# A change to a kernel

A Trainium2 kernel in raw Bass. Each change is traced through the code before it is run; then its result is given, and at the end why.

## The inputs

From the reference program:

~~~python
kernel_name = 'mk_rec_standalone_d1_rec_r8_857b22'
~~~

The reference program's inputs, by name, type and shape:

~~~text
r_x: int32 [1024, 100]
L0_rec_W1: float32 [256, 5000]
L0_rec_b1: float32 [256]
L0_rec_W2: float32 [625, 256]
L0_rec_b2: float32 [625]
~~~

## The kernel

This version passes the check below.

~~~python
import concourse.bass as bass
import concourse.mybir as mybir
from contextlib import ExitStack
BATCH, IDS, N_IDS, D, CLASSES = 1024, 100, 5000, 256, 625
P = 128
LO = 128
LO_BITS = 7
HI = -(-N_IDS // LO)
TILE = 128
TILES = BATCH // TILE
BANK = 512
D_HALVES = D // P
CUT = min(CLASSES, BANK)
BANKS_OF_CLASSES = ((0, CUT), (CUT, CLASSES))
COUNT_SLOTS = 3
STEPS = [(burst + lo, burst + hi) for burst in range(0, TILE, 32) for lo, hi in ((0, 11), (11, 22), (22, 32))]
COUNT_STEPS = len(STEPS)
BURSTS = COUNT_STEPS // COUNT_SLOTS
FIRST_BLOCKS = [(0, 32), (32, 64), (64, 96), (96, 128)]
BLOCKS = [(0, 64), (64, 96), (96, 128)]
CHUNKS = 10
CHUNK_HI = HI // CHUNKS
WHOLE_CHUNKS = [9]
HI_BEFORE = [20, 27, 31, 35]
WARM_UP = 14
KEEP_WARM = 8
assert len(HI_BEFORE) == BURSTS and TILES % 2 == 0
assert CHUNK_HI * CHUNKS == HI and 11 * HI <= BANK
def blocks_of(t):
    return FIRST_BLOCKS if t == 0 else BLOCKS
def blocks_until(t, row):
    earlier = sum(len(blocks_of(u)) for u in range(t))
    return earlier + 1 + [lo <= row < hi for lo, hi in blocks_of(t)].index(True)
def recommender(nc, ids, w1, b1, w2, b2, out):
    f32, f32r, bf16, i32 = mybir.dt.float32, mybir.dt.float32r, mybir.dt.bfloat16, mybir.dt.int32
    ALU, ACT = mybir.AluOpType, mybir.ActivationFunctionType
    with ExitStack() as ctx:
        def sb(name, shape, dt):
            return ctx.enter_context(nc.sbuf_tensor(name, shape, dt))
        def sem(name):
            return ctx.enter_context(nc.semaphore(name))
        ids_i = sb("ids_i", [IDS, BATCH], i32)
        lows_i = sb("lows_i", [IDS, BATCH], i32)
        lows = sb("lows", [IDS, BATCH, 2], bf16)
        highs = sb("highs", [IDS, BATCH, 2], bf16)
        digit = sb("digit", [P, LO], bf16)
        hot = sb("hot", [IDS, TILE, LO + HI], bf16)
        bits = sb("bits", [P, 2, HI, TILE], f32r)
        with nc.sbuf_tensor("w1_place", [P, HI, 2, D], f32) as w1_place:
            w1_s = w1_place[:, :, 1, :]
        w_parts = sb("w_parts", [P, HI, 2, D], f32r)
        w2_s = sb("w2_s", [P, D_HALVES, CLASSES], f32)
        b1_s = sb("b1_s", [P, D_HALVES], f32)
        b2_s = sb("b2_s", [P, CLASSES], f32)
        ident = sb("ident", [P, P], f32)
        h_high = sb("h_high", [TILE, D], f32)
        h = sb("h", [TILE, D], f32)
        hT = sb("hT", [P, 2, D_HALVES, TILE], f32)
        y = sb("y", [TILE, 2, CLASSES], f32)
        counts = ctx.enter_context(nc.psum_tensor("counts", [P, COUNT_SLOTS, BANK], f32))
        digit_bank = ctx.enter_context(nc.psum_tensor("digit_bank", [P, BANK], f32))
        digit_psum = digit_bank[:, 0:LO // 2].bitcast(bf16)
        wrap_psum = digit_bank[0:IDS, TILE:2 * TILE]
        id_psum = digit_bank[0:IDS, 2 * TILE:3 * TILE].bitcast(i32)
        low_psum = digit_bank[0:IDS, 3 * TILE:4 * TILE].bitcast(i32)
        acc = ctx.enter_context(nc.psum_tensor("acc", [TILE, 2 * BANK], f32))
        fin = ctx.enter_context(nc.psum_tensor("fin", [P, 2 * BANK], f32))
        fin_last = counts[:, 0:2].rearrange("p x n -> p (x n)")
        hT_psum = [acc[:, half * BANK:half * BANK + D].rearrange("p (c b) -> p c b", c=D_HALVES)
                   for half in range(2)]
        ids_landed = [sem(f"ids_landed{n}") for n in range(2)]
        small_landed = sem("small_landed")
        w_landed = [sem(f"w_landed{c}") for c in range(CHUNKS)]
        const_made = sem("const_made")
        vec_chain = sem("vec_chain")
        digit_in_psum = sem("digit_in_psum")
        digits_int = sem("digits_int")
        lows_first = sem("lows_first")
        highs_first = sem("highs_first")
        digits_ready = sem("digits_ready")
        w_high_ready = sem("w_high_ready")
        w_low_ready = sem("w_low_ready")
        w1_used = sem("w1_used")
        hot_ready = sem("hot_ready")
        counted = sem("counted")
        bits_ready = sem("bits_ready")
        acc_ready = sem("acc_ready")
        h_high_ready = sem("h_high_ready")
        h_ready = sem("h_ready")
        hT_in_psum = sem("hT_in_psum")
        hT_ready = sem("hT_ready")
        fin_ready = sem("fin_ready")
        y_ready = sem("y_ready")
        y_stored = [sem(f"y_stored{half}") for half in range(2)]
        pieces = [(0, TILE), (TILE, BATCH)]
        def rows_of(t):
            return slice(t * TILE, (t + 1) * TILE)
        def chunk(c):
            return slice(c * CHUNK_HI, (c + 1) * CHUNK_HI)
        def widen(copy, to, ints, t):
            return copy(to[:, rows_of(t), :], ints.unsqueeze(2).broadcast_to([IDS, TILE, 2]))
        block = ctx.enter_context(nc.Block())
        @block.sync
        def _(sp):
            for c in range(CHUNKS):
                if c in (0, 4):
                    lo, hi = pieces[c // 4]
                    sp.dma_start(ids_i[:, lo:hi], ids[:, lo:hi]).then_inc(ids_landed[c // 4], 16)
                sp.dma_start(w1_s[:, chunk(c), :], w1[:, chunk(c), :]).then_inc(w_landed[c], 16)
            sp.dma_start(w2_s[:, :, :], w2).then_inc(small_landed, 16)
            sp.dma_start(b1_s[:, :], b1).then_inc(small_landed, 16)
            sp.dma_start(b2_s[:, :], b2.broadcast_to([P, CLASSES])).then_inc(small_landed, 16)
            def store(t, lo=0, hi=CLASSES):
                sp.dma_start(out[rows_of(t), lo:hi], y[:, t % 2, lo:hi]).then_inc(y_stored[t % 2], 16)
            for t in range(TILES - 1):
                sp.wait_ge(y_ready, t + 1)
                store(t)
            sp.wait_ge(y_ready, TILES)
            store(TILES - 1, 0, CUT)
            sp.wait_ge(y_ready, TILES + 1)
            store(TILES - 1, CUT, CLASSES)
            sp.wait_ge(y_stored[0], 16 * (TILES // 2))
            sp.wait_ge(y_stored[1], 16 * (TILES // 2 + 1))
        @block.gpsimd
        def _(pool):
            nc.gpsimd.iota(digit[:, :], pattern=[[1, LO]], base=0, channel_multiplier=0,
                           allow_small_or_imprecise_dtypes=True).then_inc(const_made, 1)
            nc.gpsimd.memset(ident[:, :], 0.0).then_inc(const_made, 1)
            pool.wait_ge(const_made, 2)
            nc.gpsimd.affine_select(out=ident[:, :], in_=ident[:, :], compare_op=ALU.not_equal, fill=1.0,
                                    base=0, pattern=[[-1, P]], channel_multiplier=1).then_inc(const_made, 1)
            def split_low(c):
                pool.wait_ge(w_high_ready, c + 1)
                if c in WHOLE_CHUNKS:
                    pool.wait_ge(w1_used, WHOLE_CHUNKS.index(c) + 1)
                nc.gpsimd.tensor_tensor(w_parts[:, chunk(c), 1, :], w1_s[:, chunk(c), :],
                                        w_parts[:, chunk(c), 0, :].bitcast(f32), ALU.subtract)\
                    .then_inc(w_low_ready, 1)
            pool.wait_ge(lows_first, 1)
            for c in range(CHUNKS):
                split_low(c)
        @block.vector
        def _(dve):
            def cut(t, wrap, x_new, low, high):
                x = ids_i[:, rows_of(t)]
                if t > 0:
                    dve.wait_ge(digits_int, t)
                nc.vector.tensor_scalar(wrap, x, 0.0, float(N_IDS + 1), ALU.is_lt, ALU.mult).then_inc(vec_chain, 1)
                dve.wait_ge(vec_chain, 3 * t + 1)
                nc.vector.tensor_tensor(x_new, x, wrap, ALU.add).then_inc(vec_chain, 1)
                dve.wait_ge(vec_chain, 3 * t + 2)
                nc.vector.tensor_scalar(low, x_new, LO - 1, None, ALU.bitwise_and).then_inc(vec_chain, 1)
                nc.vector.tensor_scalar(high, x_new, LO_BITS, None, ALU.arith_shift_right).then_inc(digits_int, 1)
            def cut_past_gpsimd(t):
                cut(t, wrap_psum, id_psum, lows_i[:, rows_of(t)], ids_i[:, rows_of(t)])
            def one_hot(t, n):
                lo, hi = blocks_of(t)[n]
                if t > 0:
                    if n == 0 and t > 2:
                        dve.wait_ge(digits_ready, t - 2)
                    dve.wait_ge(counted, (t - 1) * COUNT_STEPS + hi // 32 * COUNT_SLOTS)
                rows = slice(t * TILE + lo, t * TILE + hi)
                for digits, at, width in ((lows, 0, LO), (highs, LO, HI)):
                    if t == 0 and n == 0 and digits is highs:
                        dve.wait_ge(highs_first, 1)
                    last = nc.vector.tensor_tensor(
                        hot[:, lo:hi, at:at + width].rearrange("m b (v w) -> m b v w", w=2),
                        digits[:, rows, :].unsqueeze(2).broadcast_to([IDS, hi - lo, width // 2, 2]),
                        digit_psum[0:IDS, 0:width].rearrange("m (v w) -> m v w", w=2).unsqueeze(1)
                        .broadcast_to([IDS, hi - lo, width // 2, 2]), ALU.is_equal)
                last.then_inc(hot_ready, 1)
            def add_halves(t):
                half = t % 2
                dve.wait_ge(h_high_ready, t + 1)
                if t > 0:
                    dve.wait_ge(hT_in_psum, t)
                nc.vector.tensor_tensor(h[:, :], acc[:, half * BANK + D:half * BANK + 2 * D], h_high[:, :], ALU.add)\
                    .then_inc(h_ready, 1)
            def finish(t):
                dve.wait_ge(fin_ready, t + 1)
                if t >= 2:
                    dve.wait_ge(y_stored[t % 2], (t // 2) * 16)
                nc.vector.tensor_tensor(y[:, t % 2, :], fin[:, 0:CLASSES], b2_s[:, :], ALU.add)\
                    .then_inc(y_ready, 1)
            dve.wait_ge(const_made, 1)
            nc.vector.tensor_copy(digit_bank[:, 0:LO // 2].bitcast(i32), digit[:, :].bitcast(i32))\
                .then_inc(digit_in_psum, 1)
            dve.wait_ge(ids_landed[0], 16)
            first_low, first_high = lows_i[:, rows_of(0)], ids_i[:, rows_of(0)]
            cut(0, first_low.bitcast(f32), first_high, first_low, first_high)
            dve.wait_ge(digit_in_psum, 1)
            dve.wait_ge(vec_chain, 3)
            widen(nc.vector.tensor_copy, lows, first_low, 0).then_inc(lows_first, 1)
            dve.wait_ge(lows_first, 1)
            for n in range(len(FIRST_BLOCKS)):
                one_hot(0, n)
            dve.wait_ge(ids_landed[1], 16)
            for t in range(1, 3):
                cut(t, wrap_psum, id_psum, low_psum, id_psum)
                dve.wait_ge(vec_chain, 3 * t + 3)
                widen(nc.vector.tensor_copy, lows, low_psum, t).then_inc(lows_first, 1)
                dve.wait_ge(digits_int, t + 1)
                widen(nc.vector.tensor_copy, highs, id_psum, t).then_inc(highs_first, 1)
                dve.wait_ge(lows_first, t + 1)
                dve.wait_ge(highs_first, t + 1)
                if t == 1:
                    for n in range(len(BLOCKS)):
                        one_hot(1, n)
            dve.wait_ge(small_landed, 3 * 16)
            for t in range(TILES - 1):
                if t + 2 < TILES:
                    one_hot(t + 2, 0)
                add_halves(t)
                if t + 3 < TILES:
                    cut_past_gpsimd(t + 3)
                if t + 2 < TILES:
                    one_hot(t + 2, 1)
                    one_hot(t + 2, 2)
                    finish(t)
            add_halves(TILES - 1)
            finish(TILES - 2)
            dve.wait_ge(y_stored[1], (TILES // 2 - 1) * 16)
            for part, (lo, hi) in enumerate(BANKS_OF_CLASSES):
                dve.wait_ge(fin_ready, TILES + part)
                nc.vector.tensor_tensor(y[:, 1, lo:hi], fin_last[:, lo:hi], b2_s[:, lo:hi], ALU.add)\
                    .then_inc(y_ready, 1)
        @block.scalar
        def _(act):
            def widen_tile(t):
                act.wait_ge(digits_int, t + 1)
                copy = lambda to, ints: nc.scalar.activation(to, ints, ACT.Copy)
                if t > 0:
                    widen(copy, lows, lows_i[:, rows_of(t)], t)
                widen(copy, highs, ids_i[:, rows_of(t)], t).then_inc(highs_first if t == 0 else digits_ready, 1)
            def split_high(c):
                act.wait_ge(w_landed[c], 16)
                nc.scalar.activation(w_parts[:, chunk(c), 0, :], w1_s[:, chunk(c), :], ACT.Copy)\
                    .then_inc(w_high_ready, 1)
            def to_bits(t, step):
                lo, hi = STEPS[step]
                act.wait_ge(counted, t * COUNT_STEPS + step + 1)
                if step == 0 and t >= 2:
                    act.wait_ge(acc_ready, t - 1)
                nc.scalar.activation(
                    bits[:, t % 2, :, lo:hi],
                    counts[:, step % COUNT_SLOTS, 0:(hi - lo) * HI].rearrange("p (b k) -> p k b", k=HI),
                    ACT.Sign).then_inc(bits_ready, 1)
            def take_high(t):
                act.wait_ge(acc_ready, t + 1)
                if t > 0:
                    act.wait_ge(h_ready, t)
                nc.scalar.activation(h_high[:, :], acc[:, t % 2 * BANK:t % 2 * BANK + D], ACT.Copy)\
                    .then_inc(h_high_ready, 1)
            def take_hT(t):
                act.wait_ge(hT_in_psum, t + 1)
                for c in range(D_HALVES):
                    last = nc.scalar.activation(hT[:, t % 2, c, :], hT_psum[t % 2][:, c, :], ACT.Identity,
                                                bias=b1_s[:, c:c + 1])
                last.then_inc(hT_ready, 1)
            def burst_to_bits(t, burst):
                for step in range(burst * COUNT_SLOTS, (burst + 1) * COUNT_SLOTS):
                    to_bits(t, step)
            widen_tile(0)
            split_high(0)
            burst_to_bits(0, 0)
            split_high(1)
            split_high(2)
            burst_to_bits(0, 1)
            split_high(3)
            burst_to_bits(0, 2)
            split_high(4)
            burst_to_bits(0, 3)
            for c in range(5, CHUNKS):
                split_high(c)
            for burst in range(BURSTS):
                burst_to_bits(1, burst)
            act.wait_ge(small_landed, 3 * 16)
            for t in range(TILES):
                take_high(t)
                for burst in range(BURSTS):
                    if t + 2 < TILES:
                        burst_to_bits(t + 2, burst)
                    if burst == 0:
                        take_hT(t)
                    if burst == 1 and t + 3 < TILES:
                        widen_tile(t + 3)
        @block.tensor
        def _(pe):
            def count(t, burst):
                pe.wait_ge(hot_ready, blocks_until(t, burst * 32 + 31))
                for step in range(burst * COUNT_SLOTS, (burst + 1) * COUNT_SLOTS):
                    if t * COUNT_STEPS + step >= COUNT_SLOTS:
                        pe.wait_ge(bits_ready, t * COUNT_STEPS + step - COUNT_SLOTS + 1)
                    lo, hi = STEPS[step]
                    for r in range(lo, hi):
                        last = nc.tensor.matmul(counts[:, step % COUNT_SLOTS, (r - lo) * HI:(r - lo + 1) * HI],
                                                hot[:, r, 0:LO], hot[:, r, LO:LO + HI], start=True, stop=True)
                    last.then_inc(counted, 1)
            def keep_warm(times):
                for _ in range(times):
                    nc.tensor.matmul(fin[:, 0:P], ident[:, :], ident[:, :], start=True, stop=True)
            def first_layer(t, lo, hi):
                half = t % 2
                if lo == 0:
                    pe.wait_ge(bits_ready, (t + 1) * COUNT_STEPS)
                    if t >= 2:
                        pe.wait_ge(h_ready, t - 1)
                for k in range(lo, hi):
                    if t == 1 and k % CHUNK_HI == 0:
                        pe.wait_ge(w_low_ready, k // CHUNK_HI + 1)
                    last = nc.tensor.matmul(acc[:, half * BANK:(half + 1) * BANK], bits[:, half, k, :],
                                            w_parts[:, k].rearrange("p x d -> p (x d)"),
                                            start=(k == 0), stop=(k == HI - 1))
                if hi == HI:
                    last.then_inc(acc_ready, 1)
            def first_tile(c, last_one=False):
                for k in range(c * CHUNK_HI, (c + 1) * CHUNK_HI):
                    if c in WHOLE_CHUNKS:
                        if k % CHUNK_HI == 0:
                            pe.wait_ge(w_landed[c], 16)
                        last = nc.tensor.matmul(acc[:, 0:D], bits[:, 0, k, :].bitcast(f32), w1_s[:, k, :],
                                                start=False, stop=False)
                    else:
                        if k % CHUNK_HI == 0:
                            pe.wait_ge(w_low_ready, c + 1)
                        last = nc.tensor.matmul(acc[:, 0:BANK], bits[:, 0, k, :],
                                                w_parts[:, k].rearrange("p x d -> p (x d)"), start=(k == 0),
                                                stop=(last_one and (k + 1) % CHUNK_HI == 0))
                if c in WHOLE_CHUNKS:
                    last.then_inc(w1_used, 1)
                elif last_one:
                    last.then_inc(acc_ready, 1)
            def transpose_h(t):
                pe.wait_ge(h_ready, t + 1)
                for c in range(D_HALVES):
                    last = nc.tensor.transpose(hT_psum[t % 2][:, c, :], h[:, c * P:(c + 1) * P], ident[:, :])
                last.then_inc(hT_in_psum, 1)
            def products(to, t, part, c):
                lo, hi = BANKS_OF_CLASSES[part]
                return nc.tensor.matmul(to[:, lo:hi], hT[:, t % 2, c, :], w2_s[:, c, lo:hi],
                                        start=(c == 0), stop=(c == D_HALVES - 1))
            def second_layer(t):
                pe.wait_ge(hT_ready, t + 1)
                if t > 0:
                    pe.wait_ge(y_ready, t)
                for part in range(2):
                    for c in range(D_HALVES):
                        last = products(fin, t, part, c)
                last.then_inc(fin_ready, 1)
            pe.wait_ge(const_made, 3)
            keep_warm(WARM_UP)
            for burst in range(BURSTS):
                count(0, burst)
                if burst < BURSTS - 1:
                    keep_warm(KEEP_WARM)
            pe.wait_ge(bits_ready, COUNT_STEPS)
            for c in range(6):
                first_tile(c)
            count(1, 0)
            first_tile(9)
            count(1, 1)
            first_tile(6)
            count(1, 2)
            first_tile(7)
            count(1, 3)
            first_tile(8, last_one=True)
            pe.wait_ge(small_landed, 3 * 16)
            for t in range(TILES - 2):
                done = 0
                for n, before in enumerate(HI_BEFORE):
                    first_layer(t + 1, done, before)
                    done = before
                    if n == 1:
                        second_layer(t)
                    count(t + 2, n)
                    if n == 0:
                        transpose_h(t)
                first_layer(t + 1, done, HI)
            t = TILES - 2
            first_layer(t + 1, 0, HI_BEFORE[1])
            transpose_h(t)
            first_layer(t + 1, HI_BEFORE[1], HI)
            pe.wait_ge(hT_ready, TILES - 1)
            pe.wait_ge(y_ready, TILES - 2)
            products(fin, t, 1, 0)
            products(fin, t, 1, 1)
            products(fin, t, 0, 0)
            transpose_h(TILES - 1)
            products(fin, t, 0, 1).then_inc(fin_ready, 1)
            pe.wait_ge(hT_ready, TILES)
            for part in range(2):
                products(fin_last, TILES - 1, part, 0)
                products(fin_last, TILES - 1, part, 1).then_inc(fin_ready, 1)
def kernel(r_x, L0_rec_W1, L0_rec_b1, L0_rec_W2, L0_rec_b2):
    import numpy as np
    import concourse.bacc as bacc
    from concourse.bass_utils import run_bass_kernel_spmd
    w1 = np.zeros((HI * LO, D), np.float32)
    w1[:N_IDS] = np.asarray(L0_rec_W1).T
    arrays = {
        "ids": np.ascontiguousarray(np.asarray(r_x).T),
        "w1": np.ascontiguousarray(w1.reshape(HI, LO, D).transpose(1, 0, 2)),
        "b1": np.ascontiguousarray(np.asarray(L0_rec_b1).reshape(D_HALVES, P).T),
        "w2": np.ascontiguousarray(np.asarray(L0_rec_W2).T.reshape(D_HALVES, P, CLASSES).transpose(1, 0, 2)),
        "b2": np.ascontiguousarray(np.asarray(L0_rec_b2).reshape(1, CLASSES)),
    }
    nc = bacc.Bacc("TRN2", target_bir_lowering=False, num_devices=1)
    drams = [nc.dram_tensor(name, a.shape, mybir.dt.from_np(a.dtype), kind="ExternalInput").ap()
             for name, a in arrays.items()]
    out = nc.dram_tensor("out", (BATCH, CLASSES), mybir.dt.float32, kind="ExternalOutput").ap()
    recommender(nc, *drams, out)
    return run_bass_kernel_spmd(nc, [arrays], core_ids=[0]).results[0]["out"]
~~~

## The check

Each version is built for the chip and then run in the instruction-level simulator with its race detector on. The run must end, and the outputs must be finite and agree with the reference within bounds. A version can fail by a data race, a semaphore race, a deadlock, NaN or inf, wrong values, a read of memory that it has not written, or a refusal by the build. The simulator fills memory that was never written with NaN and refuses most reads of bytes that still belong to an earlier tile.

## Change 1, to the kernel above

~~~diff
--- before.py
+++ after.py
@@ -22,6 +22,8 @@
 CHUNK_HI = HI // CHUNKS
 WHOLE_CHUNKS = [9]
 HI_BEFORE = [20, 27, 31, 35]
+LEFT = N_IDS - (HI - 1) * LO
+LEFT_TILES = range(1, TILES - 1)
 WARM_UP = 14
 KEEP_WARM = 8
 assert len(HI_BEFORE) == BURSTS and TILES % 2 == 0
@@ -54,6 +56,10 @@
         b2_s = sb("b2_s", [P, CLASSES], f32)
         ident = sb("ident", [P, P], f32)
         h_high = sb("h_high", [TILE, D], f32)
+        w_left = sb("w_left", [TILE, LEFT, D], f32)
+        left_bits = sb("left_bits", [TILE, 2, LEFT], f32)
+        left_term = sb("left_term", [TILE, D], f32)
+        left_sum = sb("left_sum", [TILE, D], f32)
         h = sb("h", [TILE, D], f32)
         hT = sb("hT", [P, 2, D_HALVES, TILE], f32)
         y = sb("y", [TILE, 2, CLASSES], f32)
@@ -86,6 +92,11 @@
         bits_ready = sem("bits_ready")
         acc_ready = sem("acc_ready")
         h_high_ready = sem("h_high_ready")
+        w_left_landed = sem("w_left_landed")
+        left_landed = [sem(f"left_landed{half}") for half in range(2)]
+        left_chain = sem("left_chain")
+        left_summed = sem("left_summed")
+        left_added = sem("left_added")
         h_ready = sem("h_ready")
         hT_in_psum = sem("hT_in_psum")
         hT_ready = sem("hT_ready")
@@ -110,11 +121,22 @@
             sp.dma_start(w2_s[:, :, :], w2).then_inc(small_landed, 16)
             sp.dma_start(b1_s[:, :], b1).then_inc(small_landed, 16)
             sp.dma_start(b2_s[:, :], b2.broadcast_to([P, CLASSES])).then_inc(small_landed, 16)
+            sp.dma_start(w_left[:, :, :], w1[0:LEFT, HI - 1:HI, :].rearrange("l o d -> o l d")
+                         .broadcast_to([TILE, LEFT, D])).then_inc(w_left_landed, 16)
+            def turn_left_bits(t):
+                sp.wait_ge(bits_ready, (t + 1) * COUNT_STEPS)
+                if t - 2 in LEFT_TILES:
+                    sp.wait_ge(left_summed, LEFT_TILES.index(t - 2) + 1)
+                sp.dma_start(left_bits[:, t % 2, :], bits[0:LEFT, t % 2, HI - 1, :].bitcast(f32)
+                             .rearrange("l b -> b l")).then_inc(left_landed[t % 2], 16)
             def store(t, lo=0, hi=CLASSES):
                 sp.dma_start(out[rows_of(t), lo:hi], y[:, t % 2, lo:hi]).then_inc(y_stored[t % 2], 16)
+            turn_left_bits(1)
             for t in range(TILES - 1):
                 sp.wait_ge(y_ready, t + 1)
                 store(t)
+                if t + 2 in LEFT_TILES:
+                    turn_left_bits(t + 2)
             sp.wait_ge(y_ready, TILES)
             store(TILES - 1, 0, CUT)
             sp.wait_ge(y_ready, TILES + 1)
@@ -139,6 +161,34 @@
             pool.wait_ge(lows_first, 1)
             for c in range(CHUNKS):
                 split_low(c)
+            def sum_left(t):
+                links = 2 * LEFT * LEFT_TILES.index(t)
+                pool.wait_ge(left_landed[t % 2], 16 * ((LEFT_TILES.index(t)) // 2 + 1))
+                if links > 0:
+                    pool.wait_ge(left_chain, links)
+                for n in range(LEFT):
+                    term = left_sum if n == 0 else left_term
+                    if n > 1:
+                        pool.wait_ge(left_chain, links + 2 * n - 1)
+                    last = nc.gpsimd.tensor_scalar(term[:, :], w_left[:, n, :], left_bits[:, t % 2, n:n + 1], None,
+                                                   ALU.mult)
+                    if n == LEFT - 1:
+                        last.then_inc(left_summed, 1)
+                        pool.wait_ge(left_summed, LEFT_TILES.index(t) + 1)
+                    else:
+                        last.then_inc(left_chain, 1)
+                        pool.wait_ge(left_chain, links + (1 if n == 0 else 2 * n))
+                    if n > 0:
+                        nc.gpsimd.tensor_tensor(left_sum[:, :], left_sum[:, :], left_term[:, :], ALU.add)\
+                            .then_inc(left_chain, 1)
+            def add_left(t):
+                pool.wait_ge(h_high_ready, t + 1)
+                pool.wait_ge(left_chain, 2 * LEFT * LEFT_TILES.index(t) + 2 * LEFT - 2)
+                nc.gpsimd.tensor_tensor(h_high[:, :], h_high[:, :], left_sum[:, :], ALU.add).then_inc(left_added, 1)
+            pool.wait_ge(w_left_landed, 16)
+            for t in LEFT_TILES:
+                sum_left(t)
+                add_left(t)
         @block.vector
         def _(dve):
             def cut(t, wrap, x_new, low, high):
@@ -171,7 +221,10 @@
                 last.then_inc(hot_ready, 1)
             def add_halves(t):
                 half = t % 2
-                dve.wait_ge(h_high_ready, t + 1)
+                if t in LEFT_TILES:
+                    dve.wait_ge(left_added, LEFT_TILES.index(t) + 1)
+                else:
+                    dve.wait_ge(h_high_ready, t + 1)
                 if t > 0:
                     dve.wait_ge(hT_in_psum, t)
                 nc.vector.tensor_tensor(h[:, :], acc[:, half * BANK + D:half * BANK + 2 * D], h_high[:, :], ALU.add)\
@@ -241,6 +294,8 @@
                 act.wait_ge(counted, t * COUNT_STEPS + step + 1)
                 if step == 0 and t >= 2:
                     act.wait_ge(acc_ready, t - 1)
+                    if t - 2 in LEFT_TILES:
+                        act.wait_ge(left_landed[t % 2], 16 * (LEFT_TILES.index(t - 2) // 2 + 1))
                 nc.scalar.activation(
                     bits[:, t % 2, :, lo:hi],
                     counts[:, step % COUNT_SLOTS, 0:(hi - lo) * HI].rearrange("p (b k) -> p k b", k=HI),
@@ -301,16 +356,17 @@
                     nc.tensor.matmul(fin[:, 0:P], ident[:, :], ident[:, :], start=True, stop=True)
             def first_layer(t, lo, hi):
                 half = t % 2
+                end = HI - 1 if t in LEFT_TILES else HI
                 if lo == 0:
                     pe.wait_ge(bits_ready, (t + 1) * COUNT_STEPS)
                     if t >= 2:
                         pe.wait_ge(h_ready, t - 1)
-                for k in range(lo, hi):
+                for k in range(lo, min(hi, end)):
                     if t == 1 and k % CHUNK_HI == 0:
                         pe.wait_ge(w_low_ready, k // CHUNK_HI + 1)
                     last = nc.tensor.matmul(acc[:, half * BANK:(half + 1) * BANK], bits[:, half, k, :],
                                             w_parts[:, k].rearrange("p x d -> p (x d)"),
-                                            start=(k == 0), stop=(k == HI - 1))
+                                            start=(k == 0), stop=(k == end - 1))
                 if hi == HI:
                     last.then_inc(acc_ready, 1)
             def first_tile(c, last_one=False):
~~~

### Trace

1. The diff in order.
- Constants: `LEFT = N_IDS - (HI - 1) * LO` and `LEFT_TILES = range(1, TILES - 1)`.
- SBUF: `w_left`, `left_bits`, `left_term`, `left_sum`.
- Semaphores: `w_left_landed`, `left_landed[0..1]`, `left_chain`, `left_summed`, `left_added`.
- SP: a broadcast load into `w_left`, and `turn_left_bits(t)`, which copies 8 partitions of `bits` into `left_bits[:, t % 2]`.
- Pool: `sum_left` and `add_left` after the ten `split_low` calls.
- DVE: `add_halves` waits on `left_added` for tiles in `LEFT_TILES`.
- ACT: `to_bits` gains a wait on `left_landed`.
- PE: `first_layer` ends at `HI - 1` for those tiles, and `stop` moves with it.

2. Numbers. HI = ceil(5000/128) = 40, so LEFT = 5000 - 4992 = 8. TILES = 8, so `LEFT_TILES` is 1..6, with indices 0..5.

3. SBUF space, per partition. The four id buffers take 16384, `digit` 256, `hot` 128·168·2 = 43008, `bits` 40960, and `w_parts` 81920 (the `w1_place` context has closed, so both share these bytes). Running sum: 182528. `w2_s` 5000, `b1_s` 8, `b2_s` 2500, `ident` 512 and `h_high` 1024 bring it to 191572. `w_left` 8192, `left_bits` 64, and `left_term` and `left_sum` 2048 give 201876. `h` 1024, `hT` 2048 and `y` 5000 give 209948. The usable space is about 208 KiB, leaving about 2,900 bytes. Rounding the odd sizes up to 32 costs about 100 bytes. It fits.

4. The `w_left` load. `w1[0:8, 39:40, :]` becomes [1, 8, 256] and is broadcast to [128, 8, 256]. It holds rows 4992..4999, the ones `k = 39` would have covered; the remaining rows of that block are zero padding. A repeated source is legal. `pool.wait_ge(w_left_landed, 16)` precedes the first read, and this DMA alone uses that semaphore.

5. The turning DMA. Is `bits[0:LEFT, t % 2, HI - 1, :].bitcast(f32).rearrange("l b -> b l")` a legal source? Its leading dim is the element step along a partition (128 of them), and its second dim steps whole partitions (8 of them). The Trainium skill's page "DMA: Bandwidth & Descriptors" says the DGE takes the partition from dim 0 only, so a later dim that steps partitions is mis-addressed, and that neuron-cc rejects the plain transposed form. That is a real suspicion of a refusal. Whether this check's build reaches that compiler test is not visible in the printed lines, so it remains open as a competing failure.

6. Order around `bits`. `turn_left_bits(1)` waits for `bits_ready` ≥ 24, so both writer bursts of tile 1 are complete. The overwriting tile is 3: `to_bits(3, 0)` waits for `left_landed[1]` ≥ 16. For tile 4, t - 2 = 2 has index 1, so parity 0 at 16. For tile 5, t - 2 = 3 has index 2, so parity 1 at 32. The totals match one DMA per tile per parity. Two DMAs of one parity are never in flight together, since `turn_left_bits(3)` needs bits of tile 3, which come after the wait on the first. This overlap is closed.

7. Overwriting `left_bits`. `turn_left_bits(3)` waits for `left_summed` ≥ 1. That increment sits on the n = 7 multiply of tile 1, and the earlier multiplies were already awaited through `left_chain`. Closed.

8. Does SP block itself? Calls: turn 1 first, then after stores 0..4 turns 2..6. Turn 2 needs `y_ready` 1, produced by `finish(0)`, which depends on tile 0's second layer and not on `left_added`. Turn 2 also needs `bits_ready` 36, produced by ACT's pass t = 0. No cycle arises there.

9. The Pool chain for tile 1, by hand. links = 0.
- n = 0: multiply into `left_sum`, chain 1, wait 1.
- n = 1: multiply into `left_term`, chain 2, wait 2; add, chain 3.
- n = 2: wait 3; multiply, chain 4, wait 4; add, chain 5.
- n = 6: wait 11; multiply, chain 12, wait 12; add, chain 13.
- n = 7: wait 13; the multiply takes the `if n == LEFT - 1` branch and increments `left_summed`, not the chain; wait `left_summed` 1; add, chain 14.

Every RAW and WAR between Q7 instructions is awaited inside the tile. `add_left(1)` waits for 0 + 16 - 2 = 14, which is met; it increments `left_added`.

10. Tile 2 on Pool. `links = 2 * LEFT * LEFT_TILES.index(t)` = 16·1 = 16. `sum_left(2)` first waits for `left_landed[0]` ≥ 16, which step 8 shows arriving. Then `if links > 0: pool.wait_ge(left_chain, links)` demands 16. What can raise the chain from 14? The only `then_inc(left_chain, 1)` lines are the non-final multiply and the add inside `sum_left`: 7 + 7 = 14 per tile. `add_left` does not touch it, and no other engine increments it. The next increment is behind this very wait in the Pool stream. The wait can never be met.

11. Consequences. `left_added` stays at 1. DVE in pass t = 2 reaches `add_halves(2)` and its wait for `left_added` ≥ 2, which never comes. So `h_ready` stays at 2, and ACT's `take_high(3)`, which needs `h_ready` 3, cannot run. PE stops at `transpose_h(2)`, which needs `h_ready` ≥ 3. SP waits for `y_ready` 3 and the stores never finish. All engines are stuck.

12. Remaining places. In `first_layer`, the last piece with done = 35 runs k = 35..38, `last` is bound, and `stop` falls on 38; tile 7 still runs to 39. `h_high` is ordered: ACT writes, Pool adds after `h_high_ready` t + 1, DVE reads after `left_added`, and `take_high` waits for `h_ready`. Pool operands are all SBUF, and the [128, 1] fp32 scalar is ordinary. No race is found before the stop.

13. Weighing. The stall at `pool.wait_ge(left_chain, 16)` with only 14 increments is certain on every schedule once the kernel runs. The transposed partition source of step 5 could be refused earlier by the build, but the printed lines do not settle that. The forecast is a hang in tile 2 of the Pool work, with a build refusal as the second candidate.

Verdict before the run: it deadlocks (chance of passing: 2 in 100).

### Result

The version was refused by the build.

~~~text
AssertionError: Cannot rearrange SBTensorHandle or PSumTensorHandle across different partitions
  line 467, in kernel: recommender(nc, *drams, out)
  line 114, in recommender: @block.sync
  line 134, in _: turn_left_bits(1)
  line 131, in turn_left_bits: .rearrange("l b -> b l")).then_inc(left_landed[t % 2], 16)
~~~

## Trying a fix

Step 5 left a refusal open; the message settles it. The kernel's line 131, inside `turn_left_bits(1)`, applies `.rearrange("l b -> b l")` to 8 partitions of the SBUF tensor `bits`. That moves the partition dim out of first place, and the assertion forbids it. The change added this line. The turn has to happen where no dim is a partition: a DRAM tensor. The 8 rows are stored there, SP waits for that DMA, and each row of 128 returns as a [128, 1] column of `left_bits`. Eight columns raise `left_landed` by 128 per tile, so both waits on it scale by LEFT. Step 10's hidden fault is mended too: a tile gives 14 increments of `left_chain`, not 16. Pool also waits for `left_added` before it overwrites `left_sum`.

~~~diff
--- before.py
+++ after.py
@@ -93,4 +93,6 @@
         acc_ready = sem("acc_ready")
         h_high_ready = sem("h_high_ready")
+        left_turn = nc.dram_tensor("left_turn", (2, LEFT, TILE, 1), f32, kind="ExternalOutput").ap()
+        left_stored = sem("left_stored")
         w_left_landed = sem("w_left_landed")
         left_landed = [sem(f"left_landed{half}") for half in range(2)]
@@ -128,6 +130,10 @@
                 if t - 2 in LEFT_TILES:
                     sp.wait_ge(left_summed, LEFT_TILES.index(t - 2) + 1)
-                sp.dma_start(left_bits[:, t % 2, :], bits[0:LEFT, t % 2, HI - 1, :].bitcast(f32)
-                             .rearrange("l b -> b l")).then_inc(left_landed[t % 2], 16)
+                sp.dma_start(left_turn[t % 2, :, :, 0], bits[0:LEFT, t % 2, HI - 1, :].bitcast(f32))\
+                    .then_inc(left_stored, 16)
+                sp.wait_ge(left_stored, 16 * (LEFT_TILES.index(t) + 1))
+                for n in range(LEFT):
+                    sp.dma_start(left_bits[:, t % 2, n:n + 1], left_turn[t % 2, n, :, :])\
+                        .then_inc(left_landed[t % 2], 16)
             def store(t, lo=0, hi=CLASSES):
                 sp.dma_start(out[rows_of(t), lo:hi], y[:, t % 2, lo:hi]).then_inc(y_stored[t % 2], 16)
@@ -163,8 +169,9 @@
                 split_low(c)
             def sum_left(t):
-                links = 2 * LEFT * LEFT_TILES.index(t)
-                pool.wait_ge(left_landed[t % 2], 16 * ((LEFT_TILES.index(t)) // 2 + 1))
+                links = (2 * LEFT - 2) * LEFT_TILES.index(t)
+                pool.wait_ge(left_landed[t % 2], 16 * LEFT * (LEFT_TILES.index(t) // 2 + 1))
                 if links > 0:
                     pool.wait_ge(left_chain, links)
+                    pool.wait_ge(left_added, LEFT_TILES.index(t))
                 for n in range(LEFT):
                     term = left_sum if n == 0 else left_term
@@ -184,5 +191,5 @@
             def add_left(t):
                 pool.wait_ge(h_high_ready, t + 1)
-                pool.wait_ge(left_chain, 2 * LEFT * LEFT_TILES.index(t) + 2 * LEFT - 2)
+                pool.wait_ge(left_chain, (2 * LEFT - 2) * (LEFT_TILES.index(t) + 1))
                 nc.gpsimd.tensor_tensor(h_high[:, :], h_high[:, :], left_sum[:, :], ALU.add).then_inc(left_added, 1)
             pool.wait_ge(w_left_landed, 16)
@@ -296,5 +303,5 @@
                     act.wait_ge(acc_ready, t - 1)
                     if t - 2 in LEFT_TILES:
-                        act.wait_ge(left_landed[t % 2], 16 * (LEFT_TILES.index(t - 2) // 2 + 1))
+                        act.wait_ge(left_landed[t % 2], 16 * LEFT * (LEFT_TILES.index(t - 2) // 2 + 1))
                 nc.scalar.activation(
                     bits[:, t % 2, :, lo:hi],
~~~

No SBUF pattern is transposed any more, and the Pool chain counts 14, 28 up to 84, which its adds and multiplies reach. `left_stored` orders each DRAM write before its reads; `left_summed` keeps a slot until its columns were used. SBUF space is unchanged. The risks are the extra DRAM output, the 4-byte column loads, which the build may dislike, and some ordering around `left_sum` or `h_high`. A pass is more likely than not. Chance of passing: 72 in 100.

The patched version passed the check.

The run confirms that the build accepts the turn through `left_turn` and that the check finds no race, deadlock or wrong value; the patched version was not run on a chip. The patch cures the refusal and the miscounted `left_chain` waits. It gives up the single direct turning DMA for nine per tile, an SP wait before the later stores and an extra output. No run tested the chain counts or the `left_added` wait alone. The text before the run said that the turn has to happen in DRAM, which is too strict: a TensorE transpose into PSUM, as `transpose_h` does for `h`, also exchanges partitions and columns.

## Why change 1 failed

The rule that decides the case is the builder's own: in raw Bass, a rearrange of an SBUF or PSUM operand may not move the partition dim. It applies while the body of `@block.sync` is traced, so no semaphore value matters yet. Before the change, SP's DMAs kept the partition dim of SBUF first; `kernel` transposes the weights and ids on the host.

The second fault is a count. A wait can ask only for increments that some earlier or concurrent instruction supplies.

On a chip. The build refuses this version, so no program exists and nothing reaches a chip.

The trace in hindsight. Step 5 quoted the right expression, then left the question open because the printed lines did not show "whether this check's build reaches that compiler test". Step 13 then ranked it below the hang. The trace weighed only a compiler test, while the refusal came from an assertion in `rearrange` itself, before any compiler test. The code shows [8, 128] turned to [128, 8] on an SBUF operand, the plain transposed form that the Trainium skill's DMA page says neuron-cc rejects, and the check builds every version before it runs. A likely refusal at build time should have outranked a stall that needs a running program.

The stall in step 10 survives a recount, though no run reached it in the failing version. The patched version does not have it: its waits between tiles ask for multiples of 14. The space sum of step 3, 209948 bytes, also recounts correctly. Step 6 has one slip: it speaks of "both writer bursts of tile 1", but `BURSTS` is 12 / 3 = 4. The wait for `bits_ready` ≥ 24 covers all four bursts, so the conclusion of that step stands.

To carry over. When a change rearranges an SBUF or PSUM operand, write out its dims and check that the partition dim is still first. Rank a refusal of that pattern ahead of any deadlock that only a running program could reach.
